# A change to a kernel

A Trainium2 kernel in raw Bass for eight cores. Each change is traced through the code before it is run; then its result is given, and at the end why.

## The kernel

This version passes the check below.

~~~python
from contextlib import ExitStack
import concourse.bass as bass
from concourse import mybir
FP32 = mybir.dt.float32
INT32 = mybir.dt.int32
ALU = mybir.AluOpType
ACT = mybir.ActivationFunctionType
AXIS = mybir.AxisListType
CORES = 8
BATCH, FIELDS, DIM, DENSE = 1024, 32, 64, 16
HID1, HID2 = 512, 256
PART = 128
ROWS = BATCH // CORES
PAIRS = FIELDS * (FIELDS - 1) // 2
FEATURES = PAIRS + DENSE
KT = FEATURES // PART
O1 = HID1 // PART
O2 = HID2 // PART
BANK = 512
BANK_PAIRS = BANK // DIM
BLOCKS = FIELDS // 2
assert ROWS == PART and FEATURES == KT * PART
PAUSED, PAUSE = 22, 470
RING = 3
PROD_RING = 8
MOVED_BLOCK = 8
FOLD_BLOCK = 5
FOLD_WIDTHS = (DIM // 2, DIM // 4)
SUM_LAG = {False: 1, True: 4}
WARM = 2
W_FIRST, W_CHUNK = (6, 14, 22, 22), 23
TURN_BANKS = 2
GATHER_BOUND = 6
TURN_AHEAD = 2
Z_LAG = 6
def act_share(block):
    return 1 if block >= 10 else 3 if block > FOLD_BLOCK else 2
def pair_row(i, j):
    return i * (2 * FIELDS - i - 1) // 2 + j - i - 1
class Step:
    def __init__(self, block, j, count, pieces, banks, fields):
        self.block, self.j, self.count, self.pieces, self.banks, self.fields = block, j, count, pieces, banks, fields
        self.near = fields is not None
        self.fold = not self.near and block <= FOLD_BLOCK and not (block == 0 and j + 2 * BANK_PAIRS > FIELDS)
        self.act = count if self.near else min(act_share(block), count if count > 2 else count // 2)
        self.places = []
    def column(self, bank, k):
        if self.near:
            i = self.fields[k] - 1
            return pair_row(i, i + 1)
        return pair_row(2 * self.block + bank, self.j) + k
    def columns(self):
        return [self.column(b, k) for b in range(self.banks) for k in range(self.count)]
def near_step(block, blocks):
    fields = [2 * m + 1 for m in sorted(blocks)]
    return Step(block, None, len(fields), [(0, 0, f - 1, f, 1) for f in fields], 1, fields)
def plan():
    steps = []
    for m in reversed(range(BLOCKS)):
        if m == 0:
            steps.append(near_step(0, (0, 1)))
        for n, j in enumerate(range(2 * m + 2, FIELDS, BANK_PAIRS)):
            count = min(BANK_PAIRS, FIELDS - j)
            half = 1 if m == MOVED_BLOCK and n == 0 else 0
            steps.append(Step(m, j, count, [(0, half, 2 * m, j, count), (1, 1, 2 * m + 1, j, count)], 2, None))
        if m == MOVED_BLOCK:
            steps.append(near_step(m, range(MOVED_BLOCK, BLOCKS)))
        if m == 2:
            steps.append(near_step(m, range(2, MOVED_BLOCK)))
    halves = ([], [])
    for step in steps:
        for bank, half, i, j, count in step.pieces:
            step.places.append(len(halves[half]))
            halves[half].extend(pair_row(i, j + k) for k in range(count))
    assert len(halves[0]) == len(halves[1]) == PAIRS // 2
    assert sorted(halves[0] + halves[1]) == list(range(PAIRS))
    return halves, steps
HALVES, STEPS = plan()
HALF_PAIRS = PAIRS // 2
NSTEPS = len(STEPS)
FOLDS = [s for s, step in enumerate(STEPS) if step.fold]
DVE_SUMS = [s for s, step in enumerate(STEPS) if step.act < step.count]
def first_step(m):
    return next(s for s, step in enumerate(STEPS) if step.block == m)
def last_step_of_tile(k):
    return max(s for s, step in enumerate(STEPS) if any(PART * k <= c < PART * (k + 1) for c in step.columns()))
def w_loads():
    ends, at = [], 0
    for n in W_FIRST:
        at += n
        ends.append(at)
    while at < HALF_PAIRS:
        at = min(at + W_CHUNK, HALF_PAIRS)
        ends.append(at)
    return list(zip([0] + ends, ends))
W_LOADS = w_loads()
def load_of(place):
    return next(n for n, (first, end) in enumerate(W_LOADS) if first <= place < end)
def transposes():
    uses = [(0, "x", BLOCKS - 1)]
    for m in reversed(range(BLOCKS - 1)):
        at = first_step(m)
        uses.append((at if m >= BLOCKS - GATHER_BOUND else at - TURN_AHEAD, "x", m))
    uses += [(min(last_step_of_tile(k) + Z_LAG, NSTEPS), "z", k) for k in range(1, KT)]
    uses.append((NSTEPS, "z", 0))
    return sorted(uses, key=lambda u: u[0])
TRANSPOSES = transposes()
FIELD_USE = {m: u for u, (_, what, m) in enumerate(TRANSPOSES) if what == "x"}
TILE_USE = {k: u for u, (_, what, k) in enumerate(TRANSPOSES) if what == "z"}
def build(nc, ids, dense, tables, W, W_top1, b_top1, W_top2, b_top2, W_top3, y):
    with ExitStack() as ctx:
        def sb(name, shape, dt=FP32):
            return ctx.enter_context(nc.sbuf_tensor(name, shape, dt))
        def ps(name, shape):
            return ctx.enter_context(nc.psum_tensor(name, shape, FP32))
        def sem(name):
            return ctx.enter_context(nc.semaphore(name))
        ids_sb = sb("ids_sb", [PART, FIELDS], INT32)
        rows = sb("rows", [PART, FIELDS, DIM])
        x_stat = sb("x_stat", [PART, BLOCKS, ROWS])
        x_moved = sb("x_moved", [PART, ROWS])
        w = sb("w", [PART, HALF_PAIRS * DIM])
        prod = sb("prod", [PART, PROD_RING, 2, BANK_PAIRS, DIM])
        z = sb("z", [PART, FEATURES])
        zT = sb("zT", [PART, KT, ROWS])
        h1T = sb("h1T", [PART, O1, ROWS])
        h2T = sb("h2T", [PART, O2, ROWS])
        w1 = sb("w1", [PART, KT, HID1])
        w2 = sb("w2", [PART, O1, HID2])
        w3 = sb("w3", [PART, O2])
        b1 = sb("b1", [PART, O1])
        b2 = sb("b2", [PART, O2])
        ident = sb("ident", [PART, PART])
        y_sb = sb("y_sb", [1, ROWS])
        pause = sb("pause", [PART, PAUSED, PAUSE])
        left = ps("left", [PART, RING, 2, BANK_PAIRS, DIM])
        turned = ps("turned", [PART, TURN_BANKS, BANK // ROWS, ROWS])
        h1_slot, h2_slot = NSTEPS % RING, (NSTEPS + 1) % RING
        h1_acc = left[:, h1_slot, :, :, :].rearrange("p h n e -> p h (n e)")
        h2_acc = left[:, h2_slot, :, :, :].rearrange("p h n e -> p h (n e)")
        y_bank = TILE_USE[0] % TURN_BANKS
        y_acc = turned[0:1, 1 - y_bank, 0, :]
        ids_in = sem("ids_in")
        fields_in = [sem(f"fields_in{m}") for m in range(BLOCKS)]
        w_in = [sem(f"w_in{n}") for n in range(len(W_LOADS))]
        w1_in, w2_in, w3_in = sem("w1_in"), sem("w2_in"), sem("w3_in")
        dense_in, b1_in, b2_in = sem("dense_in"), sem("b1_in"), sem("b2_in")
        ident_zeroed, ident_made = sem("ident_zeroed"), sem("ident_made")
        turned_ready, turned_copied = sem("turned_ready"), sem("turned_copied")
        left_ready, prod_ready = sem("left_ready"), sem("prod_ready")
        halved, folded = sem("halved"), sem("folded")
        act_summed, dve_summed = sem("act_summed"), sem("dve_summed")
        h1_ready, h1_relu, h2_ready = sem("h1_ready"), sem("h1_relu"), sem("h2_ready")
        h2_relu = [sem(f"h2_relu{t}") for t in range(O2)]
        y_added, y_ready, y_out = sem("y_added"), sem("y_ready"), sem("y_out")
        def dve_sums(s):
            return sum(t <= s for t in DVE_SUMS)
        block = ctx.enter_context(nc.Block())
        @block.sync
        def _(sp):
            sp.dma_start(ids_sb[:, :], ids).then_inc(ids_in, 16)
            for n, (first, end) in enumerate(W_LOADS):
                cols = slice(DIM * first, DIM * end)
                sp.dma_start(w[:, cols], W[:, cols]).then_inc(w_in[n], 16)
            sp.dma_start(w1[:, :, :], W_top1.rearrange("(k p) n -> p k n", p=PART)).then_inc(w1_in, 16)
            sp.dma_start(w2[:, :, :], W_top2.rearrange("(k p) n -> p k n", p=PART)).then_inc(w2_in, 16)
            sp.wait_ge(y_ready, 1)
            sp.dma_start(y.rearrange("b a -> a b"), y_sb[:, :]).then_inc(y_out, 16)
            sp.wait_ge(y_out, 16)
        @block.gpsimd
        def _(pool):
            nc.gpsimd.memset(ident[:, :], 0.0).then_inc(ident_zeroed, 1)
            pool.wait_ge(ident_zeroed, 1)
            nc.gpsimd.affine_select(out=ident[:, :], in_=ident[:, :], compare_op=ALU.not_equal, fill=1.0,
                                    base=0, pattern=[[-1, PART]], channel_multiplier=1).then_inc(ident_made, 1)
            pool.wait_ge(ids_in, 16)
            for f in reversed(range(FIELDS)):
                if f < PAUSED:
                    nc.gpsimd.memset(pause[:, f, :], 0.0)
                nc.gpsimd.indirect_dma_start(
                    rows[:, f, :], None, tables[f][:, :],
                    bass.IndirectOffsetOnAxis(ap=ids_sb[:, f:f + 1], axis=0),
                ).then_inc(fields_in[f // 2], 16)
            for m in range(BLOCKS):
                pool.wait_ge(fields_in[m], 32)
            for s in FOLDS:
                pool.wait_ge(prod_ready, s + 1)
                terms = prod[:, s % PROD_RING, :, STEPS[s].act:STEPS[s].count, :]
                for n, width in enumerate(FOLD_WIDTHS):
                    if n:
                        pool.wait_ge(halved, FOLDS.index(s) + 1)
                    fold = nc.gpsimd.tensor_tensor(terms[:, :, :, 0:width], terms[:, :, :, 0:width],
                                                   terms[:, :, :, width:2 * width], ALU.add)
                    fold.then_inc(folded if width == FOLD_WIDTHS[-1] else halved, 1)
        @block.tensor
        def _(pe):
            def free_bank(u):
                if u >= TURN_BANKS:
                    pe.wait_ge(turned_copied, u - TURN_BANKS + 1)
            def turn_fields(m, u):
                pe.wait_ge(fields_in[m], 32)
                free_bank(u)
                nc.tensor.transpose(turned[:, u % TURN_BANKS, 0, :],
                                    rows[:, 2 * m:2 * m + 2, :].rearrange("p f d -> p (f d)"),
                                    ident[:, :]).then_inc(turned_ready, 1)
            def turn_tile(k, u):
                s = last_step_of_tile(k)
                pe.wait_ge(act_summed, s + 1)
                pe.wait_ge(dve_summed, dve_sums(s))
                if k == KT - 1:
                    pe.wait_ge(dense_in, 16)
                free_bank(u)
                nc.tensor.transpose(turned[:, u % TURN_BANKS, 0, :], z[:, PART * k:PART * k + PART],
                                    ident[:, :]).then_inc(turned_ready, 1)
            def add_tile(k):
                pe.wait_ge(turned_copied, TILE_USE[k] + 1)
                for o in range(O1):
                    at = ROWS * (o % 2)
                    last = nc.tensor.matmul(h1_acc[:, o // 2, at:at + ROWS], w1[:, k, PART * o:PART * o + PART],
                                            zT[:, k, :], start=(k == KT - 1 and o % 2 == 0), stop=(k == 0), skip_group_check=True)
                    if k == 0 and o % 2:
                        last.then_inc(h1_ready, 1)
            pe.wait_ge(ident_made, 1)
            loads_seen = set()
            for s, step in enumerate(STEPS):
                if s >= RING:
                    pe.wait_ge(prod_ready, s - RING + 1)
                for u, (at, what, which) in enumerate(TRANSPOSES):
                    if at == s:
                        (turn_fields if what == "x" else turn_tile)(which, u)
                if s == first_step(step.block):
                    pe.wait_ge(turned_copied, FIELD_USE[step.block] + 1)
                for n, ((bank, half, i, j, count), place) in enumerate(zip(step.pieces, step.places)):
                    for load in sorted({load_of(place), load_of(place + count - 1)} - loads_seen):
                        pe.wait_ge(w_in[load], 16)
                        loads_seen.add(load)
                    at = slice(DIM * half, DIM * half + DIM)
                    k = n if step.near else 0
                    x = x_stat[at, i // 2, :] if half == i % 2 else x_moved[at, :]
                    last = nc.tensor.matmul(left[:, s % RING, bank, k:k + count, :].rearrange("p n e -> p (n e)"),
                                            x, w[at, DIM * place:DIM * (place + count)], start=True, stop=True)
                last.then_inc(left_ready, 1)
            pe.wait_ge(prod_ready, NSTEPS - RING + 1)
            pe.wait_ge(w1_in, 16)
            for u, (at, what, which) in enumerate(TRANSPOSES):
                if at == NSTEPS and which:
                    turn_tile(which, u)
            for k in reversed(range(1, KT)):
                add_tile(k)
            pe.wait_ge(turned_copied, TILE_USE[0])
            for s in range(NSTEPS - 1 - WARM, NSTEPS - 1):
                pe.wait_ge(act_summed, s + 1)
                nc.tensor.matmul(turned[:, 1 - y_bank, :, :].rearrange("p n e -> p (n e)"), ident[:, :], w1[:, 0, :],
                                 start=True, stop=True)
            turn_tile(0, TILE_USE[0])
            add_tile(0)
            pe.wait_ge(prod_ready, NSTEPS - RING + 2)
            pe.wait_ge(w2_in, 16)
            for k in range(O1):
                pe.wait_ge(h1_relu, k + 1)
                for t in range(O2):
                    last = nc.tensor.matmul(h2_acc[:, t, 0:ROWS], w2[:, k, PART * t:PART * t + PART], h1T[:, k, :],
                                            start=(k == 0), stop=(k == O1 - 1))
                    if k == O1 - 1:
                        last.then_inc(h2_ready, 1)
            pe.wait_ge(w3_in, 16)
            pe.wait_ge(turned_copied, TILE_USE[0])
            for t in range(O2):
                pe.wait_ge(h2_relu[t], 1)
                last = nc.tensor.matmul(y_acc, w3[:, t:t + 1], h2T[:, t, :], start=(t == 0), stop=(t == O2 - 1))
            last.then_inc(y_added, 1)
        @block.vector
        def _(dve):
            def multiply(s):
                step = STEPS[s]
                dve.wait_ge(left_ready, s + 1)
                if s >= PROD_RING:
                    dve.wait_ge(act_summed, s - PROD_RING + 1)
                    if dve_sums(s - PROD_RING):
                        dve.wait_ge(dve_summed, dve_sums(s - PROD_RING))
                out = prod[:, s % PROD_RING, 0:step.banks, 0:step.count, :]
                factor = left[:, s % RING, 0:step.banks, 0:step.count, :]
                if step.near:
                    fields = rows[:, step.fields[0]:step.fields[-1] + 1:2, :]
                    nc.vector.tensor_tensor(out[:, 0, :, :], factor[:, 0, :, :], fields, ALU.mult).then_inc(prod_ready, 1)
                    return
                fields = rows[:, step.j:step.j + step.count, :].rearrange("p n e -> p (n e)")
                nc.vector.tensor_tensor(out.rearrange("p h n e -> p h (n e)"), factor.rearrange("p h n e -> p h (n e)"),
                                        fields.unsqueeze(1).broadcast_to([PART, 2, step.count * DIM]),
                                        ALU.mult).then_inc(prod_ready, 1)
            def sum_rest(s):
                step = STEPS[s]
                dve.wait_ge(prod_ready, s + 1)
                if step.fold:
                    dve.wait_ge(folded, FOLDS.index(s) + 1)
                n = step.count - step.act
                first, second = step.column(0, step.act), step.column(1, step.act)
                out = z[:, first:first + 2 * (second - first)].rearrange("p (h n) -> p h n", h=2)[:, :, 0:n]
                terms = prod[:, s % PROD_RING, :, step.act:step.count, 0:FOLD_WIDTHS[-1] if step.fold else DIM]
                nc.vector.tensor_reduce(out, terms, AXIS.X, ALU.add).then_inc(dve_summed, 1)
            summed = 0
            for s in range(NSTEPS):
                multiply(s)
                while summed < len(DVE_SUMS) and DVE_SUMS[summed] <= s - SUM_LAG[STEPS[DVE_SUMS[summed]].fold]:
                    sum_rest(DVE_SUMS[summed])
                    summed += 1
            for s in DVE_SUMS[summed:]:
                sum_rest(s)
            dve.wait_ge(h2_ready, 2)
            dve.wait_ge(b2_in, 16)
            nc.vector.tensor_scalar(h2T[:, 1, :], h2_acc[:, 1, 0:ROWS], b2[:, 1:2], 0.0, ALU.add, ALU.max).then_inc(h2_relu[1], 1)
            dve.wait_ge(y_added, 1)
            nc.vector.tensor_copy(y_sb[:, :], y_acc).then_inc(y_ready, 1)
        @block.scalar
        def _(act):
            act.dma_start(b1[:, :], b_top1).then_inc(b1_in, 16)
            act.dma_start(z[:, PAIRS:FEATURES], dense).then_inc(dense_in, 16)
            with nc.allow_non_contiguous_dma(reason="a bias and a column, 1 KB each"):
                act.dma_start(b2[:, :], b_top2.rearrange("(t p) -> p t", p=PART)).then_inc(b2_in, 16)
                act.dma_start(w3[:, :], W_top3.rearrange("(t p) a -> p (t a)", p=PART)).then_inc(w3_in, 16)
            def copy_turned(u):
                at, what, which = TRANSPOSES[u]
                act.wait_ge(turned_ready, u + 1)
                source = turned[:, u % TURN_BANKS, 0, :]
                if what == "z":
                    nc.scalar.copy(zT[:, which, :], source).then_inc(turned_copied, 1)
                    return
                if which == MOVED_BLOCK:
                    nc.scalar.copy(x_moved[DIM:PART, :], source[0:DIM, :])
                nc.scalar.copy(x_stat[:, which, :], source).then_inc(turned_copied, 1)
            def sum_first(s):
                step = STEPS[s]
                act.wait_ge(prod_ready, s + 1)
                for bank in range(step.banks):
                    for k in range(step.act):
                        terms = prod[:, s % PROD_RING, bank, k, :]
                        col = step.column(bank, k)
                        last = nc.scalar.activation(terms, terms, ACT.Copy, accum_out=z[:, col:col + 1])
                last.then_inc(act_summed, 1)
            done = 0
            for s in range(NSTEPS):
                while done < len(TRANSPOSES) and TRANSPOSES[done][0] <= s + 2 and TRANSPOSES[done][0] < NSTEPS:
                    copy_turned(done)
                    done += 1
                sum_first(s)
            for u in range(done, len(TRANSPOSES)):
                copy_turned(u)
            act.wait_ge(b1_in, 16)
            for o in range(O1):
                if o % 2 == 0:
                    act.wait_ge(h1_ready, o // 2 + 1)
                at = ROWS * (o % 2)
                nc.scalar.activation(h1T[:, o, :], h1_acc[:, o // 2, at:at + ROWS], ACT.Relu,
                                     bias=b1[:, o:o + 1]).then_inc(h1_relu, 1)
            act.wait_ge(b2_in, 16)
            act.wait_ge(h2_ready, 1)
            nc.scalar.activation(h2T[:, 0, :], h2_acc[:, 0, 0:ROWS], ACT.Relu, bias=b2[:, 0:1]).then_inc(h2_relu[0], 1)
def kernel(**inputs):
    import numpy as np
    import concourse.bacc as bacc
    from concourse.bass_utils import run_bass_kernel_spmd
    nc = bacc.Bacc("TRN2", target_bir_lowering=False, num_devices=CORES)
    W = np.asarray(inputs["L0_rec_W"])
    weights = {"W": np.ascontiguousarray(np.concatenate(
        [W[half].transpose(1, 0, 2).reshape(DIM, HALF_PAIRS * DIM) for half in HALVES]))}
    weights["b_top1"] = np.ascontiguousarray(np.asarray(inputs["b_top1"]).reshape(O1, PART).T)
    for name in [f"tbl_{f}" for f in range(FIELDS)] + ["W_top1", "W_top2", "b_top2", "W_top3"]:
        weights[name] = np.ascontiguousarray(inputs[name])
    batch = {name: np.asarray(inputs[name]) for name in ("ids", "dense_ctx")}
    in_maps = [{**{f"in_{n}": a for n, a in weights.items()},
                **{f"in_{n}": np.ascontiguousarray(a[ROWS * c:ROWS * (c + 1)]) for n, a in batch.items()}}
               for c in range(CORES)]
    ap = {name: nc.dram_tensor(name, a.shape, mybir.dt.from_np(a.dtype), kind="ExternalInput").ap()
          for name, a in in_maps[0].items()}
    y = nc.dram_tensor("out_y", (ROWS, 1), FP32, kind="ExternalOutput").ap()
    build(nc, ap["in_ids"], ap["in_dense_ctx"], [ap[f"in_tbl_{f}"] for f in range(FIELDS)], ap["in_W"],
          ap["in_W_top1"], ap["in_b_top1"], ap["in_W_top2"], ap["in_b_top2"], ap["in_W_top3"], y)
    r = run_bass_kernel_spmd(nc, in_maps, core_ids=list(range(CORES)))
    return np.concatenate([r.results[c]["out_y"] for c in range(CORES)])
~~~

## The check

Each version is built for the chip and then run in the instruction-level simulator with its race detector on. The run must end, and the outputs must be finite and agree with the reference within bounds. A version can fail by a data race, a semaphore race, a deadlock, NaN or inf, wrong values, a read of memory that it has not written, or a refusal by the build. The simulator fills memory that was never written with NaN and refuses most reads of bytes that still belong to an earlier tile.

## Change 1, to the kernel above

~~~diff
--- before.py
+++ after.py
@@ -20,7 +20,11 @@
 BANK_PAIRS = BANK // DIM
 BLOCKS = FIELDS // 2
 assert ROWS == PART and FEATURES == KT * PART
-PAUSED, PAUSE = 22, 470
+PICKED = 6
+CHUNK, CHUNKS = 8, 125
+SPLIT = 112
+HOT_RING = 3
+PAUSED, PAUSE = 16, 470
 RING = 3
 PROD_RING = 8
 MOVED_BLOCK = 8
@@ -33,6 +37,7 @@
 GATHER_BOUND = 6
 TURN_AHEAD = 2
 Z_LAG = 6
+FIRST_PICKED = FIELDS - PICKED
 def act_share(block):
     return 1 if block >= 10 else 3 if block > FOLD_BLOCK else 2
 def pair_row(i, j):
@@ -115,7 +120,12 @@
             return ctx.enter_context(nc.psum_tensor(name, shape, FP32))
         def sem(name):
             return ctx.enter_context(nc.semaphore(name))
+        assert all(tables[f].shape[0] == CHUNK * CHUNKS for f in range(FIRST_PICKED, FIELDS))
         ids_sb = sb("ids_sb", [PART, FIELDS], INT32)
+        ids_f = sb("ids_f", [PART, PICKED])
+        numbers = sb("numbers", [PART, CHUNK])
+        whole = sb("whole", [PART, PICKED, CHUNK, DIM])
+        hot = sb("hot", [PART, HOT_RING, CHUNK, ROWS])
         rows = sb("rows", [PART, FIELDS, DIM])
         x_stat = sb("x_stat", [PART, BLOCKS, ROWS])
         x_moved = sb("x_moved", [PART, ROWS])
@@ -140,8 +150,13 @@
         h2_acc = left[:, h2_slot, :, :, :].rearrange("p h n e -> p h (n e)")
         y_bank = TILE_USE[0] % TURN_BANKS
         y_acc = turned[0:1, 1 - y_bank, 0, :]
-        ids_in = sem("ids_in")
-        fields_in = [sem(f"fields_in{m}") for m in range(BLOCKS)]
+        banks = left[:, :, :, :, :].rearrange("p r h n e -> p (r h) (n e)")
+        spread = [banks[0:CHUNKS, 4, :], banks[0:CHUNKS, 5, :], turned[0:CHUNKS, 0, :, :].rearrange("p n b -> p (n b)")]
+        found = [banks[:, k, 0:2 * DIM] for k in (2, 3, 4)]
+        ids_in, ids_cast, numbers_made = sem("ids_in"), sem("ids_cast"), sem("numbers_made")
+        whole_in = [sem(f"whole_in{n}") for n in range(PICKED)]
+        spread_ready, hot_made, found_ready, picked = sem("spread_ready"), sem("hot_made"), sem("found_ready"), sem("picked")
+        fields_in = [sem(f"fields_in{m}") for m in range(FIRST_PICKED // 2)]
         w_in = [sem(f"w_in{n}") for n in range(len(W_LOADS))]
         w1_in, w2_in, w3_in = sem("w1_in"), sem("w2_in"), sem("w3_in")
         dense_in, b1_in, b2_in = sem("dense_in"), sem("b1_in"), sem("b2_in")
@@ -159,6 +174,10 @@
         @block.sync
         def _(sp):
             sp.dma_start(ids_sb[:, :], ids).then_inc(ids_in, 16)
+            for n in range(PICKED):
+                table = tables[FIELDS - 1 - n].rearrange("(r q) d -> r q d", q=CHUNK)
+                sp.dma_start(whole[0:SPLIT, n, :, :], table[0:SPLIT, :, :]).then_inc(whole_in[n], 16)
+                sp.dma_start(whole[SPLIT:CHUNKS, n, :, :], table[SPLIT:CHUNKS, :, :]).then_inc(whole_in[n], 16)
             for n, (first, end) in enumerate(W_LOADS):
                 cols = slice(DIM * first, DIM * end)
                 sp.dma_start(w[:, cols], W[:, cols]).then_inc(w_in[n], 16)
@@ -173,16 +192,16 @@
             pool.wait_ge(ident_zeroed, 1)
             nc.gpsimd.affine_select(out=ident[:, :], in_=ident[:, :], compare_op=ALU.not_equal, fill=1.0,
                                     base=0, pattern=[[-1, PART]], channel_multiplier=1).then_inc(ident_made, 1)
+            nc.gpsimd.iota(numbers[:, :], pattern=[[1, CHUNK]], base=0, channel_multiplier=CHUNK,
+                           allow_small_or_imprecise_dtypes=True).then_inc(numbers_made, 1)
             pool.wait_ge(ids_in, 16)
-            for f in reversed(range(FIELDS)):
+            for f in reversed(range(FIRST_PICKED)):
                 if f < PAUSED:
                     nc.gpsimd.memset(pause[:, f, :], 0.0)
                 nc.gpsimd.indirect_dma_start(
                     rows[:, f, :], None, tables[f][:, :],
                     bass.IndirectOffsetOnAxis(ap=ids_sb[:, f:f + 1], axis=0),
                 ).then_inc(fields_in[f // 2], 16)
-            for m in range(BLOCKS):
-                pool.wait_ge(fields_in[m], 32)
             for s in FOLDS:
                 pool.wait_ge(prod_ready, s + 1)
                 terms = prod[:, s % PROD_RING, :, STEPS[s].act:STEPS[s].count, :]
@@ -198,7 +217,10 @@
                 if u >= TURN_BANKS:
                     pe.wait_ge(turned_copied, u - TURN_BANKS + 1)
             def turn_fields(m, u):
-                pe.wait_ge(fields_in[m], 32)
+                if 2 * m >= FIRST_PICKED:
+                    pe.wait_ge(picked, BLOCKS - m)
+                else:
+                    pe.wait_ge(fields_in[m], 32)
                 free_bank(u)
                 nc.tensor.transpose(turned[:, u % TURN_BANKS, 0, :],
                                     rows[:, 2 * m:2 * m + 2, :].rearrange("p f d -> p (f d)"),
@@ -221,6 +243,18 @@
                     if k == 0 and o % 2:
                         last.then_inc(h1_ready, 1)
             pe.wait_ge(ident_made, 1)
+            pe.wait_ge(ids_cast, 1)
+            for n in range(PICKED):
+                nc.tensor.matmul(spread[n // 2][:, ROWS * (n % 2):ROWS * (n % 2) + ROWS],
+                                 ids_f[:, PICKED - 1 - n:PICKED - n].broadcast_to([PART, CHUNKS]), ident[:, :], start=True, stop=True).then_inc(spread_ready, 1)
+            for n in range(PICKED):
+                pe.wait_ge(hot_made, n + 1)
+                pe.wait_ge(whole_in[n], 32)
+                at = DIM * (1 - n % 2)
+                for q in range(CHUNK):
+                    last = nc.tensor.matmul(found[n // 2][:, at:at + DIM], hot[0:CHUNKS, n % HOT_RING, q, :], whole[0:CHUNKS, n, q, :],
+                                            start=(q == 0), stop=(q == CHUNK - 1), skip_group_check=True)
+                last.then_inc(found_ready, 1)
             loads_seen = set()
             for s, step in enumerate(STEPS):
                 if s >= RING:
@@ -298,6 +332,17 @@
                 out = z[:, first:first + 2 * (second - first)].rearrange("p (h n) -> p h n", h=2)[:, :, 0:n]
                 terms = prod[:, s % PROD_RING, :, step.act:step.count, 0:FOLD_WIDTHS[-1] if step.fold else DIM]
                 nc.vector.tensor_reduce(out, terms, AXIS.X, ALU.add).then_inc(dve_summed, 1)
+            dve.wait_ge(ids_in, 16)
+            nc.vector.tensor_copy(ids_f[:, :], ids_sb[:, FIRST_PICKED:FIELDS]).then_inc(ids_cast, 1)
+            dve.wait_ge(numbers_made, 1)
+            for n in range(PICKED):
+                dve.wait_ge(spread_ready, n // 2 * 2 + 2)
+                if n >= HOT_RING:
+                    dve.wait_ge(found_ready, n - HOT_RING + 1)
+                nc.vector.tensor_tensor(hot[0:CHUNKS, n % HOT_RING, :, :],
+                                        spread[n // 2][:, ROWS * (n % 2):ROWS * (n % 2) + ROWS].unsqueeze(1).broadcast_to([CHUNKS, CHUNK, ROWS]),
+                                        numbers[0:CHUNKS, :].unsqueeze(2).broadcast_to([CHUNKS, CHUNK, ROWS]),
+                                        ALU.is_equal).then_inc(hot_made, 1)
             summed = 0
             for s in range(NSTEPS):
                 multiply(s)
@@ -337,6 +382,10 @@
                         col = step.column(bank, k)
                         last = nc.scalar.activation(terms, terms, ACT.Copy, accum_out=z[:, col:col + 1])
                 last.then_inc(act_summed, 1)
+            for n in range(0, PICKED, 2):
+                f = FIELDS - 2 - n
+                act.wait_ge(found_ready, n + 2)
+                nc.scalar.copy(rows[:, f:f + 2, :].rearrange("p f d -> p (f d)"), found[n // 2]).then_inc(picked, 1)
             done = 0
             for s in range(NSTEPS):
                 while done < len(TRANSPOSES) and TRANSPOSES[done][0] <= s + 2 and TRANSPOSES[done][0] < NSTEPS:
~~~

### Trace

1. The diff, hunk by hunk.
   - Constants: PICKED 6, CHUNK 8, CHUNKS 125, SPLIT 112, HOT_RING 3, FIRST_PICKED 26. PAUSED falls from 22 to 16.
   - SBUF: new `ids_f`, `numbers`, `whole`, `hot`, and an assert of 1000 rows for tables 26..31.
   - PSUM: aliases `banks`, `spread`, `found` over `left` and `turned`. Semaphores: `ids_cast`, `numbers_made`, `whole_in[6]`, `spread_ready`, `hot_made`, `found_ready`, `picked`; `fields_in` shrinks to 13.
   - SP: twelve table loads before W.
   - Pool: an iota; 26 gathers instead of 32; the closing waits on `fields_in` removed.
   - PE: `turn_fields` waits on `picked` for blocks 13..15; six spread matmuls and six groups of eight picking matmuls come before the steps.
   - DVE: a cast and six compares before `multiply(0)`.
   - ACT: three copies into `rows` before its loop.

2. Space. The old SBUF total is about 175152 bytes per partition. `pause` falls from 41360 to 30080. The new tiles take 24 + 32 + 12288 + 12288 = 24632, giving about 188504. The Trainium skill's SBUF page leaves about 208 KiB, or 212992, so there is ample room. PSUM is unchanged: `left` has 6 banks and `turned` 2.

3. Alias banks. `left` slot 0 is banks 0,1; slot 1 is 2,3; slot 2 is 4,5; `turned` is 6,7. So `spread` is banks 4, 5, 6, and `found` is the first 128 columns of banks 2, 3, 4. Bank 4 serves both spread[0] and found[2].

4. Values of the spread. `ids_f[:, PICKED - 1 - n:PICKED - n].broadcast_to([PART, CHUNKS])` as stationary against `ident` gives out[r, b] = ids[b] on 125 partitions by 128 columns. For n=0 the column is 5, field 31; for n=5 it is 0, field 26. Each operand is SBUF fp32 and the output is PSUM fp32, 512 bytes inside one bank. The ids lie below 1000, so the product with 1.0 is exact in fp32.

5. Does the second `start=True` in a bank spoil the first half? For n=1, columns 128..255 of bank 4 are written with the flag set. The PSUM page says only the bits are cleared, not the data, and nothing accumulates on the first half afterwards. It stays intact.

6. The compare. `numbers` is 8r+q by iota with channel multiplier 8 and step 1. `hot[r,q,b]` is 1 where ids[b] equals 8r+q. One input is PSUM and one is SBUF, within VectorE's rule of one PSUM tensor input; the output is [125, 8, 128] in SBUF. `numbers_made` and `spread_ready` cover the two producers, `ids_cast` covers the cast for PE, and `ids_in` at 16 covers the cast's input.

7. Does DVE read a spread bank while PE writes it? The wait is `spread_ready, n // 2 * 2 + 2`: 2, 2, 4, 4, 6, 6. Both matmuls of a bank are therefore complete before its first read. PE at that time writes only the next bank.

8. The pick. For n=0, `hot[0:CHUNKS, 0, q, :]` by `whole[0:CHUNKS, 0, q, :]`, summed over q, gives table row ids[b] for 64 columns. `at` is 64, so field 31 goes to the upper half of found[0]; n=1 puts field 30 in the lower half. ACT copies to `rows[:, 30:32]`, then 28 and 26 with found[1] and found[2]. The order is right. The n=1 group's start clears bits for the finished n=0 group only, so no sum is lost.

9. Who writes `whole`? Partitions 0:112 and 112:125 come by two loads, and `whole_in[n]` must reach 32, the full count of both. Partial increments cannot satisfy that. Partitions 125..127 are never read, in `hot` either.

10. The `hot` ring. DVE n=3, 4, 5 rewrite slots 0, 1, 2 after `found_ready` 1, 2, 3, each set by the last matmul of the group that read the slot. PE reads after `hot_made` n+1. Since DVE n=3 needs only group 0, whose compare is long done, there is no cycle.

11. Bank 4 twice. PE's group n=4 writes found[2] over spread[0]. It waits `hot_made` 5, so compares 0 and 1, the sole readers of bank 4, have completed. At that point DVE may be on n=5, reading bank 6. Different banks, so no collision.

12. ACT copies against PE. Copy 0 reads bank 2 after `found_ready` 2 while PE is on bank 3 or later; copy 1 reads bank 3 after 4 while PE is on bank 4; copy 2 reads bank 4 after 6. Could the steps overtake these reads? Step 0 (block 14) uses banks 0,1, and before it PE has waited `picked` 1 for block 15 and 2 for block 14. Step 1 (block 13) writes banks 2,3; its own transposition waits `picked` 3. Step 2 therefore writes banks 4,5 after all copies. The hazard is shut by `pe.wait_ge(picked, BLOCKS - m)`.

13. Transposes on bank 6. u=0 has no `free_bank` wait, and spread[2] was there. PE has passed `hot_made` 6 in group n=5, so DVE's reads are over. u=1 takes bank 7, untouched before; u=2 waits `turned_copied` 1.

14. Reads of `rows` by DVE. `multiply(0)` reads fields 30,31 after `left_ready` 1, which follows PE's `picked` waits. Step 1 reads 28..31 after `picked` 3. Step 2 reads 26..31, again covered. Lower fields still go through `fields_in[m]`, m up to 12, two gathers each, 32.

15. The removed Pool waits. Pool itself reads `prod`, guarded by `prod_ready` and `halved`, never `rows`. PE still waits all thirteen `fields_in`, so each gather is finished before y. `pause` has no reader.

16. Deadlock. DVE's preamble needs only SP, Pool's iota and PE; PE's needs Pool's `ident_made`, DVE and loads; ACT's needs PE. None waits on a later stage: PE's first `picked` wait comes after all six groups are issued. The iota stands before Pool's gathers.

17. Table size: the assert demands 1000 rows for six tables; the input shapes are not printed.

18. Forecast: no fault was met. The riskiest access is step 1 and step 2 writing banks that ACT copies from, closed by the `picked` waits at blocks 14 and 13. What remains open is the unseen table height and the builder's view of the zero-step stationary operand. A pass is expected.

Verdict before the run: it passes the check (chance of passing: 87 in 100).

### Result

The version passed the check. It also gave the right result on a Trainium2 chip.

## Why change 1 passed

A near version failed with a data race:

~~~text
PsumBankConflict: PSUM bank conflict (core 0): DVE READ(left) and the earlier PE WRITE(left) both use PSUM bank 4, partitions 0-31, and nothing orders them: the earlier instruction is PE instruction #4 and engine DVE is only synchronized with PE instructions through #1.
Prior Instruction I-268 :  PE Matmult out=[dt.float32@left_set+2432:[[3072, 125], [1, 128]]] in=[dt.float32@ident_set:[[128, 128], [1, 128]], dt.float32@ids_f_set+2:[[6, 128], [0, 125]]] start_tensor_calc=True stop_tensor_calc=True tile_size=(128, 128) tile_position=(0, 0)  update:S[spread_ready]++1
[cut]
~~~

From that version to this one:

~~~diff
--- before.py
+++ after.py
@@ -151,6 +151,7 @@
         y_bank = TILE_USE[0] % TURN_BANKS
         y_acc = turned[0:1, 1 - y_bank, 0, :]
-        spread = left[:, 2, :, :, :].rearrange("p h n e -> p (h n e)").rearrange("p (f b) -> p f b", b=ROWS)
-        found = left[:, 1, 0, :, :]
+        banks = left[:, :, :, :, :].rearrange("p r h n e -> p (r h) (n e)")
+        spread = [banks[0:CHUNKS, 4, :], banks[0:CHUNKS, 5, :], turned[0:CHUNKS, 0, :, :].rearrange("p n b -> p (n b)")]
+        found = [banks[:, k, 0:2 * DIM] for k in (2, 3, 4)]
         ids_in, ids_cast, numbers_made = sem("ids_in"), sem("ids_cast"), sem("numbers_made")
         whole_in = [sem(f"whole_in{n}") for n in range(PICKED)]
@@ -245,12 +246,12 @@
             pe.wait_ge(ids_cast, 1)
             for n in range(PICKED):
-                nc.tensor.matmul(spread[0:CHUNKS, n, :], ids_f[:, PICKED - 1 - n:PICKED - n].broadcast_to([PART, CHUNKS]),
-                                 ident[:, :], start=True, stop=True).then_inc(spread_ready, 1)
+                nc.tensor.matmul(spread[n // 2][:, ROWS * (n % 2):ROWS * (n % 2) + ROWS],
+                                 ids_f[:, PICKED - 1 - n:PICKED - n].broadcast_to([PART, CHUNKS]), ident[:, :], start=True, stop=True).then_inc(spread_ready, 1)
             for n in range(PICKED):
                 pe.wait_ge(hot_made, n + 1)
                 pe.wait_ge(whole_in[n], 32)
-                k = (n ^ 1) % BANK_PAIRS
+                at = DIM * (1 - n % 2)
                 for q in range(CHUNK):
-                    last = nc.tensor.matmul(found[:, k, :], hot[0:CHUNKS, n % HOT_RING, q, :], whole[0:CHUNKS, n, q, :],
+                    last = nc.tensor.matmul(found[n // 2][:, at:at + DIM], hot[0:CHUNKS, n % HOT_RING, q, :], whole[0:CHUNKS, n, q, :],
                                             start=(q == 0), stop=(q == CHUNK - 1), skip_group_check=True)
                 last.then_inc(found_ready, 1)
@@ -336,9 +337,9 @@
             dve.wait_ge(numbers_made, 1)
             for n in range(PICKED):
-                dve.wait_ge(spread_ready, n + 1)
+                dve.wait_ge(spread_ready, n // 2 * 2 + 2)
                 if n >= HOT_RING:
                     dve.wait_ge(found_ready, n - HOT_RING + 1)
                 nc.vector.tensor_tensor(hot[0:CHUNKS, n % HOT_RING, :, :],
-                                        spread[0:CHUNKS, n, :].unsqueeze(1).broadcast_to([CHUNKS, CHUNK, ROWS]),
+                                        spread[n // 2][:, ROWS * (n % 2):ROWS * (n % 2) + ROWS].unsqueeze(1).broadcast_to([CHUNKS, CHUNK, ROWS]),
                                         numbers[0:CHUNKS, :].unsqueeze(2).broadcast_to([CHUNKS, CHUNK, ROWS]),
                                         ALU.is_equal).then_inc(hot_made, 1)
@@ -385,5 +386,5 @@
                 f = FIELDS - 2 - n
                 act.wait_ge(found_ready, n + 2)
-                nc.scalar.copy(rows[:, f:f + 2, :], found[:, n:n + 2, :]).then_inc(picked, 1)
+                nc.scalar.copy(rows[:, f:f + 2, :].rearrange("p f d -> p (f d)"), found[n // 2]).then_inc(picked, 1)
             done = 0
             for s in range(NSTEPS):
~~~

The fragile place is a PSUM bank shared by a matmul still writing and an engine already reading. The PSUM skill page gives the rule: any two engines on one bank and quadrant must be ordered, whichever columns they touch.

The near version put `spread` in slot 2 of `left`, so pieces 0 to 3 shared bank 4. Its compares 0 to 2 waited for PE only with `dve.wait_ge(spread_ready, n + 1)`. The message names `left_set+2432`: 2432 is 384 past 2048, the start of bank 4, so this is piece n=3, the fourth matmul. DVE was "only synchronized with PE instructions through #1", which fits compare 0.

The new version keeps two pieces per bank, in banks 4, 5 and 6, and waits `dve.wait_ge(spread_ready, n // 2 * 2 + 2)`: both writers of a bank have finished before its first reader starts. Bank 4 is written again by `found[2]`, but only after `pe.wait_ge(hot_made, n + 1)` reaches 5, past compares 0 and 1.

`found` was likewise one bank, where ACT's copy likely met later groups (not run). It now has one bank per pair, copied after `act.wait_ge(found_ready, n + 2)`. The main steps reuse those banks only after PE's `picked` waits.

The trace in hindsight. Step 7 decided the point where the near version broke, with steps 11 and 12 closing the reuse of bank 4 and ACT's reads; the last step ranked the ACT copies first instead.

Step 7 is false in "PE at that time writes only the next bank": after `spread_ready` 2 PE may be writing bank 5 or bank 6, and as compares advance also `found` banks 2, 3 and 4. The safe fact is that none of these writes meets the bank being read. Step 12 is false in the same way in "copy 1 reads bank 3 after 4 while PE is on bank 4": after its last group PE waits only for `picked` 1 before it transposes block 15 into bank 6, so it may be there during copy 1, which is harmless because copy 1 reads bank 3.

The pass settles the doubts of steps 17 and 18: the tables have 1000 rows, or the assert would have stopped the build, and the builder accepts the zero-step stationary operand. The chip run gave the right result too.

To carry over. When a change packs several matmul outputs into one PSUM bank that another engine reads, check that the reader's wait counts every writer of that bank, not only the piece it reads, and that any later write to the bank waits for those readers.
